# A change to a kernel

A Trainium2 kernel in raw Bass. Each change is traced through the code before it is run; then its result is given, and at the end why.

## The inputs

From the reference program:

~~~python
kernel_name = 'mk_decoder_postln_d2_seqx_r8_5334b3'
~~~

The reference program's inputs, by name, type and shape:

~~~text
x: float32 [16, 128, 256]
ctx_2048: float32 [16, 128, 256]
L0_attn_W: float32 [512, 256]
L0_attn_b: float32 [512]
L0_xattn_ssm_kernel: float32 [16, 256]
L0_xattn_D: float32 [16]
L0_ffn_select_weight: float32 [8, 256, 8]
L0_ffn_select_mean_diff: float32 [8, 256]
L0_ffn_imp_center: float32 [8]
L0_ffn_imp_slope: float32 [8]
L0_ffn_lora_update: float32 [8, 256, 8]
L0_ffn_lora_degen: float32 [8, 256, 8]
L0_ffn_bias_w: float32 [8, 256]
L0_ffn_debias_w: float32 [8, 256]
L1_attn_Wq: float32 [256, 256]
L1_attn_Wk: float32 [64, 256]
L1_attn_Wv: float32 [64, 256]
L1_attn_Wo: float32 [256, 256]
L1_xattn_ln_w: float32 [256]
L1_xattn_ln_b: float32 [256]
L1_xattn_wq: float32 [2048, 256]
L1_xattn_wq_scale: float32 []
L1_xattn_q_in_scale: float32 [256]
L1_xattn_wqx: float32 [2048, 256]
L1_xattn_wqx_scale: float32 []
L1_xattn_qx_in_scale: float32 [256]
L1_xattn_wk: float32 [1024, 256]
L1_xattn_wk_scale: float32 []
L1_xattn_k_in_scale: float32 [256]
L1_xattn_wv: float32 [1024, 256]
L1_xattn_wv_scale: float32 []
L1_xattn_v_in_scale: float32 [256]
L1_xattn_w_kv_x: float32 [2048, 256]
L1_xattn_qln_w: float32 [128]
L1_xattn_qln_b: float32 [128]
L1_xattn_kln_w: float32 [128]
L1_xattn_kln_b: float32 [128]
L1_xattn_qxln_w: float32 [128]
L1_xattn_qxln_b: float32 [128]
L1_xattn_kxln_w: float32 [128]
L1_xattn_kxln_b: float32 [128]
L1_xattn_wproj: float32 [256, 4096]
L1_xattn_proj_w_scale: float32 []
L1_xattn_proj_in_scale: float32 []
L1_xattn_proj_smooth: float32 [4096]
L1_ffn_w_gate: float32 [256, 8]
L1_ffn_w1: float32 [8, 256, 512]
L1_ffn_w3: float32 [8, 256, 512]
L1_ffn_w2: float32 [8, 512, 256]
~~~

## The kernel

This version passes the check below. Parts that the changes do not touch are left out, as marked.

~~~python
import numpy as np
import concourse.bass as bass
from concourse import mybir
from contextlib import ExitStack
F32, F32R, BF16 = mybir.dt.float32, mybir.dt.float32r, mybir.dt.bfloat16
I32, U16 = mybir.dt.int32, mybir.dt.uint16
ACT = mybir.ActivationFunctionType
ALU = mybir.AluOpType
AX = mybir.AxisListType
B, S, C = 16, 128, 256
P = 128
CB = C // P
TOK = B * S
W512 = 512
NTG = TOK // W512
LN_EPS = 1e-5
WARM_UP = 8
CH, CD = 16, 8
NE0, NS0 = 8, 8
SEL, UPD = NE0 * NS0, NE0 * NS0
FW = SEL + UPD + NE0
HQ, HKV, HD = 16, 4, 16
G, D = 8, 128
UW = 4 * D
# ... lines 25 to 29 left out
E, I = 8, 512
IB = I // P
SOFTCAP = 30.0
PIECE = 2
UP_PIECES = 2 * E // PIECE
ROWS = 32
WARM_UNITS, WARM_PRODUCTS, WARM_AT_END, BY_PE = 4, 7, 10, (0, 2, 3, 7)
# ... lines 37 to 46 left out
class Links:
    def __init__(self, eng, sem):
        self.eng, self.sem, self.base, self.n, self.i, self.per = eng, sem, 0, 0, None, 0
# ... lines 50 to 54 left out
    def __call__(self, ins):
        ins.then_inc(self.sem, 1)
# ... lines 57 to 62 left out
        self.b, self.g, self.n, self.peeled, self.b_par, self.turn = b, g, b * per + g, peeled, b_par, turn
    def before(self, k):
        return not self.peeled or self.n >= k
def skewed(eng, outer, per, stages, peel=1):
    def step(b, g, i=None, j=0):
        for stage, lag in stages:
            at, back = (g - lag) % per, -((g - lag) // per)
            if i is not None:
                stage(Unit(i * peel + (j - back), at, per, False, (j - back) % 2, i + (j - back) // 2))
            elif 0 <= b - back < outer:
                stage(Unit(b - back, at, per, True, (b - back) % 2, (b - back) // 2))
    loops = outer // peel - 1
    for b in range(peel):
        for g in range(per):
            step(b, g)
    if loops:
        with eng.Fori(1, loops + 1) as i:
            for j in range(peel):
                for g in range(per):
                    step(None, g, i, j)
    for b in range(peel * (loops + 1), outer):
        for g in range(per):
            step(b, g)
    for g in range(max(lag for _, lag in stages)):
        step(outer + g // per, g % per)
def build(nc, io, stop=99):
    ctx = ExitStack()
    with ctx:
        held = []
        def sem(name):
            held.append(nc.alloc_semaphore(name=name))
            return held[-1]
        def layer(f, *a, **k):
            f(*a, **k, **args)
            nc.clear_and_free_semaphores(list(held))
            held.clear()
            nc.all_engine_barrier()
        def sbuf(c, name, shape, dt):
            return c.enter_context(nc.sbuf_tensor(name, shape, dt))
        X = sbuf(ctx, "X", [P, B, C], F32)
        XT = sbuf(ctx, "XT", [P, CB, TOK], F32)
        small = sbuf(ctx, "small", [P, NSMALL], F32)
        ident = sbuf(ctx, "ident", [P, P], F32)
        row_stats = sbuf(ctx, "row_stats", [P, B, 6], F32)
        ps = [ctx.enter_context(nc.psum_tensor(f"ps{i}", [P, W512], F32)) for i in range(8)]
        def col(name, k=0):
            a = SMALL[name][0] + k
            return small[:, a:a + 1]
# ... lines 111 to 116 left out
        args = dict(nc=nc, io=io, sem=sem, sbuf=sbuf, X=X, XT=XT, small=small, ident=ident, ps=ps,
                    col=col, cols=cols)
        with ExitStack() as conv_ctx:
            ct = sbuf(conv_ctx, "ct", [P, CB, TOK], F32)
            d_ct = nc.alloc_semaphore(name="context_loaded")
            layer(scan_layer, ct, d_ct)
            layer(norm_layer, "n0", from_channels=True)
            layer(conv_layer, ct, d_ct)
        layer(norm_layer, "n1", from_channels=True)
        if stop > 2:
            layer(routed_layer)
        with ExitStack() as quant_ctx:
            quant = Quant(quant_ctx, sbuf) if stop > 3 else None
            with ExitStack() as causal_ctx:
                causal = CausalWeights(causal_ctx, sbuf, nc) if stop > 3 else None
                if stop > 2:
# ... lines 133 to 140 stand in the diff
        if stop > 5:
            experts = Experts(ctx, sbuf, nc, rows_stored)
            layer(gate_layer, experts)
            layer(moe_layer, experts)
            return
        out_done = sem("out_done")
        with nc.Block() as block:
# ... lines 148 to 151 left out
def norm_layer(tag, nc, io, sem, sbuf, X, XT, small, ident, ps, col, cols, from_channels=False,
               back=True, dst=None, eps=LN_EPS, affine=None, through=None, stats=None, early=None):
    dst = X if dst is None else dst
    ctx = ExitStack()
    HB = B // 2
    with ctx:
        st = stats if stats is not None else sbuf(ctx, tag + "_st", [P, B, 6], F32)
        total, diff, var, rstd, shift, power = (sbuf(ctx, f"{tag}_m{k}", [P, B], F32) for k in range(6))
# ... lines 160 to 175 left out
        with nc.Block() as block:
            if through:
                @block.sync
                def _(sp):
                    halves = [slice(half * HB, half * HB + HB) for half in range(2)]
                    for half, h in enumerate(halves):
                        sp.dma_start(X[:, h, :], through[0][half * HB * P:(half + 1) * HB * P, :].rearrange(
                            "(b p) c -> p b c", p=P)).then_inc(d_in[half], 16)
                    for half, h in enumerate(halves):
# ... lines 185 to 193 left out
            def _(pe):
                if from_channels:
                    for b in range(B):
                        for k in range(CB):
                            mm = pe.transpose(tile(b)[:, k * P:(k + 1) * P], XT[:, k, b * S:(b + 1) * S], ident[:, :])
                        if b % 2:
                            mm.then_inc(s_tok, 1)
                if back and not from_channels:
# ... lines 202 to 217 left out
            def _(act):
                if early is not None:
                    early.pack(act)
                def evacuate(tg):
                    for k in range(CB):
                        act.wait_ge(s_back, tg * 2 + k + 1)
                        out, bank = XT[:, k, tg * W512:(tg + 1) * W512], ps[tg * 2 + k][:, :]
                        if affine:
                            ins = act.activation(out, bank, ACT.Identity, bias=col(affine[1], k), scale=col(affine[0], k))
                        else:
                            ins = act.activation(out, bank, ACT.Copy)
                        ins.then_inc(s_free, 1)
                for half in range(2):
                    act.wait_ge(s_shift, half + 1)
                    for b in range(half * HB + BY_DVE, half * HB + HB):
                        act.activation(dst[:, b, :], tile(b), ACT.Identity, bias=shift[:, b:b + 1],
                                       scale=rstd[:, b:b + 1]).then_inc(s_norma, 1)
# ... lines 235 to 241 left out
            def _(pool):
                pool.memset(power[:, :], -0.5).then_inc(s_cst, 1)
                pool.wait_ge(s_cst, 1)
                for half in range(2):
                    h = slice(half * HB, half * HB + HB)
                    pool.wait_ge(s_var, half + 1)
                    pool.tensor_tensor(rstd[:, h], var[:, h], power[:, h], ALU.pow).then_inc(s_rstd, 1)
# ... lines 249 to 251 left out
            def _(dve):
                link = Links(dve, s_link)
                def statistics(half):
                    if through:
                        dve.wait_ge(d_in[half], 16)
                    if stats is None:
                        for b in range(half * HB, half * HB + HB):
                            if from_channels and b % 2 == 0:
                                dve.wait_ge(s_tok, b // 2 + 1)
                            ins = dve.bn_stats(st[:, b, :], tile(b))
# ... lines 262 to 284 left out
def scan_layer(ct, d_ct, nc, io, sem, sbuf, X, XT, small, ident, ps, col, cols):
    ctx = ExitStack()
    with ctx:
# ... lines 288 to 295 left out
        with nc.Block() as block:
# ... lines 297 to 318 left out
            def _(act):
                for tg in range(NTG):
                    if tg >= 2:
                        act.wait_ge(s_scan, 2 * (tg - 1))
                    for m in range(4):
                        act.wait_ge(s_mm, 4 * tg + m + 1)
                        out = (gate if m < CB else val)[:, tg % 2, m % CB, :]
                        act.activation(out, ps[(tg % 2) * 4 + m][:, :], ACT.Sigmoid if m < CB else ACT.Tanh,
                                       bias=col("ab", m)).then_inc(s_act, 1)
            @block.gpsimd
            def _(pool):
                pool.memset(ident[:, :], 0.0).then_inc(s_id, 1)
# ... lines 331 to 352 left out
def conv_layer(ct, d_c, nc, io, sem, sbuf, X, XT, small, ident, ps, col, cols):
    ctx = ExitStack()
    with ctx:
# ... lines 356 to 364 left out
        s_sum, s_mean, s_shift, s_fold = (sem("b_" + n) for n in ("sum", "mean", "shift", "fold"))
# ... lines 366 to 369 left out
        def head(u):
            return u.b * 4 + u.g // 2
        with nc.Block() as block:
# ... lines 373 to 385 left out
            def _(pool):
# ... lines 387 to 391 left out
                def products(u):
# ... lines 393 to 395 left out
                    for k in range(CB):
                        c = ct_v[:, k, half:half + HB, bass.ds(head(u) * CD, CD)]
                        ins = pool.tensor_tensor(kv[:, u.g % 2, k, :].rearrange("p (b j i) -> p b j i", j=CD, i=CD),
                                                 c.unsqueeze(3).to_broadcast([P, HB, CD, CD]),
                                                 c.unsqueeze(2).to_broadcast([P, HB, CD, CD]), ALU.mult)
                    ins.then_inc(s_kv, 1)
                skewed(pool, CH // 4, 8, [(products, 0)])
            @block.tensor
            def _(pe):
                def conv(u):
                    pe.wait_ge(s_kv, u.n + 1)
                    if u.g % 2 == 0:
                        pe.wait_ge(s_tz, head(u) + 1)
# ... lines 409 to 416 left out
            def _(dve):
# ... lines 418 to 424 left out
                def queries(u):
# ... lines 426 to 441 left out
                dve.tensor_tensor(XT[:, :, :], XT[:, :, :], res[:, :, :], ALU.add).then_inc(s_add, 1)
                dve.wait_ge(s_add, 1)
def routed_layer(nc, io, sem, sbuf, X, XT, small, ident, ps, col, cols):
    ctx = ExitStack()
    with ctx:
# ... lines 447 to 449 left out
        pr = sbuf(ctx, "pr", [P, CB, FW], F32)
# ... lines 451 to 468 left out
        s_one, s_pr, s_cm, s_cst, s_mm, s_u, s_z, s_ex, s_mk, s_t, s_te, s_o, s_x, s_link = (
            sem("c_" + n) for n in ("one", "pr", "cm", "cst", "mm", "u", "z", "ex", "mk", "t", "te", "o", "x", "link"))
        def over(a, n):
            return a.unsqueeze(2).to_broadcast([P, B, n])
        with nc.Block() as block:
# ... lines 474 to 484 left out
            def _(pool):
                pool.memset(ones[:, :], 1.0)
                for n in range(NE0):
                    ins = pool.memset(prio[:, n:n + 1], float(NE0 - n))
                ins.then_inc(s_one, 1)
# ... lines 490 to 519 left out
            def _(act):
                for b in range(B):
                    ins = act.activation(sq[:, b, :], X[:, b, :], ACT.Square, accum_out=xx[:, b:b + 1])
                ins.then_inc(s_sq, 1)
                act.wait_ge(s_z, 1)
                act.activation(gt[:, :, :], sc[:, :, :], ACT.Exp, scale=-1.0).then_inc(s_ex, 1)
                for q in range(B // 4):
                    act.wait_ge(s_t, q + 1)
                    act.activation(mkt[:, 4 * q:4 * q + 4, :],
                                   ps[q][0:UPD + NE0, :].rearrange("p (b s) -> p b s", b=4), ACT.Copy).then_inc(s_te, 1)
            @block.vector
            def _(dve):
# ... lines 532 to 540 left out
                dve.tensor_tensor(pr[:, :, SEL + UPD:FW], m, m, ALU.mult).then_inc(s_pr, 1)
# ... lines 542 to 545 left out
                for q in range(B // 2):
# ... lines 547 to 550 left out
                    ins = dve.tensor_copy(xm[:, 2 * q:2 * q + 2, :], bank[:, :, SEL + UPD:FW])
# ... lines 552 to 577 left out
                for h in range(2):
                    bs = slice(h * 8, h * 8 + 8)
                    ins = dve.tensor_tensor(mk[:, bs, 0:UPD].rearrange("p b (n s) -> p b n s", s=NS0),
                                            u_[:, bs, SEL:SEL + UPD].rearrange("p b (n s) -> p b n s", s=NS0),
                                            mk[:, bs, UPD:UPD + NE0].unsqueeze(3).to_broadcast([P, 8, NE0, NS0]), ALU.mult)
                ins.then_inc(s_mk, 1)
# ... lines 584 to 589 left out
class CausalWeights:
    def __init__(self, ctx, sbuf, nc):
        self.wq = sbuf(ctx, "d_wq", [P, CB, C], F32)
        self.wk = sbuf(ctx, "d_wk", [P, CB, P], F32)
        self.wv = sbuf(ctx, "d_wv", [P, CB, HKV * HD], F32)
        self.wo = sbuf(ctx, "d_wo", [P, 2, C], F32)
        self.wide_q = sbuf(ctx, "wide_q", [P, CB, HQ // HKV * P], F32)
        self.wide_k = sbuf(ctx, "wide_k", [P, CB, P], F32)
        self.identb = sbuf(ctx, "identb", [P, P], BF16)
        self.mask = sbuf(ctx, "mask", [P, HQ // HKV, P], BF16)
# ... lines 600 to 602 left out
        self.LOADS = 16 * (3 + HKV)
    def load(self, sp, io):
        for name, dst in (("d_wq", self.wide_q), ("d_wk", self.wide_k), ("d_wv", self.wv)):
            sp.dma_start(dst[:, :, :], io[name].rearrange("(k p) n -> p k n", p=P)).then_inc(self.loaded, 16)
        for h in range(HKV):
            sp.dma_start(self.wo[h * 32:(h + 1) * 32, :, :],
                         io["d_wo"][h * 64:(h + 1) * 64, :].rearrange("(t r) n -> r t n", r=32)).then_inc(self.loaded, 16)
    def pack(self, act):
        act.wait_ge(self.loaded, self.LOADS)
        for k in range(CB):
            for r in range(2):
                wide = self.wide_q[:, k, :].rearrange("p (t r h s) -> p r t h s", t=2, r=2, h=HKV)[:, r, :, :, 0:HD]
                act.activation(self.wq[:, k, :].rearrange("p (t h r d) -> p r t h d", t=2, h=HKV, r=2)[:, r, :, :, :],
                               wide, ACT.Copy).then_inc(self.packed, 1)
        for r in range(2):
            act.activation(self.wk[:, :, :].rearrange("p k (h r d) -> p r k h d", h=HKV, r=2)[:, r, :, :, :],
                           self.wide_k[:, :, :].rearrange("p k (h s) -> p k h s", h=HKV)[:, :, :, 0:HD],
                           ACT.Copy).then_inc(self.packed, 1)
    def fill(self, pool):
# ... lines 622 to 625 left out
        pool.affine_select(out=self.mask[:, :, :], in_=self.mask[:, :, :], compare_op=ALU.is_ge, fill=-1e30,
                           base=0, pattern=[[0, HQ // HKV], [-1, P]], channel_multiplier=1).then_inc(self.filled, 1)
# ... lines 628 to 631 left out
        self.b, self.n, self.par = b, b, b % 2
def causal_layer(held_weights, row_stats, quant, nc, io, sem, sbuf, X, XT, small, ident, ps, col, cols):
    ctx = ExitStack()
    with ctx:
        QB = HQ // HKV
        ROWS = P // HKV
        own = held_weights
        identb, mask, v = own.identb, own.mask, own.v
        side = sbuf(ctx, "side", [P, 2, HKV], F32)
# ... lines 641 to 643 left out
        neg = sbuf(ctx, "neg", [P, 2, HKV, QB], F32)
        pr = sbuf(ctx, "d_pr", [P, 2, HKV, QB, P], F32)
        tot = sbuf(ctx, "d_tot", [P, 2, HKV, QB], F32)
        rec = sbuf(ctx, "rec", [P, 2, HKV, QB], F32)
        pt = sbuf(ctx, "pt_", [P, HKV, 2, 2, P], F32)
        cxt = sbuf(ctx, "cxt", [P, 2, 2, P], F32)
        weights = Weights("sw_", quant, 0, io, sem, sbuf, ctx)
# ... lines 651 to 657 stand in the diff
        def head(u, h):
            return HKV * u.b + h + 1
        def batches(stages):
            for step in range(B + max(lag for _, lag in stages)):
                for stage, lag in stages:
                    if 0 <= step - lag < B:
                        stage(Batch(step - lag))
        with nc.Block() as block:
# ... lines 666 to 670 left out
            def _(pool):
                def normalise(h):
                    def stage(u):
                        pool.wait_ge(s_rc, head(u, h))
                        pool.tensor_tensor(pr[:, u.par, h, :, :], pr[:, u.par, h, :, :],
                                           rec[:, u.par, h, :].unsqueeze(2).to_broadcast([P, QB, P]), ALU.mult
                                           ).then_inc(s_pn, 1)
                    return stage
                def low(u):
                    i = u.b - 4
                    if 0 <= i < PIECES:
# ... lines 682 to 688 stand in the diff
                pe.wait_ge(own.packed, 6)
                pe.wait_ge(own.filled, 2)
                def project(u):
                    x = XT[:, :, u.b * S:(u.b + 1) * S]
                    if u.b >= 1:
                        pe.wait_ge(s_q, u.b)
                        pe.wait_ge(s_k, u.b)
# ... lines 696 to 702 left out
                    for k in range(CB):
                        mm = pe.matmul(bP[:, VALUES:VALUES + HKV * HD], x[:, k, :], own.wv[:, k, :],
                                       start=(k == 0), stop=(k == CB - 1))
                    mm.then_inc(s_mm, 1)
                def masks(heads):
                    def stage(u):
                        for h in heads:
                            if u.b >= 1:
                                pe.wait_ge(s_ex, HKV * (u.b - 1) + h + 1)
                            pe.matmul(bS[h][:, :], identb[:, :], mask[:, :, :].rearrange("p t k -> p (t k)"),
                                      start=True, stop=False)
                    return stage
                def scores(u):
                    pe.wait_ge(s_q, u.b + 1)
                    pe.wait_ge(s_k, u.b + 1)
                    for t in range(2):
                        for h in range(HKV):
                            mm = pe.matmul(bS[h][:, t * C:(t + 1) * C], qt[rows(h), u.par, t, :],
                                           kd[rows(h), u.par, :, :].rearrange("p r k -> p (r k)"), start=False, stop=(t == 1))
                    mm.then_inc(s_s, 1)
# ... lines 723 to 737 stand in the diff
                        for h in range(HKV):
                            mm = pe.matmul(bF[rows(h), 0:C], v[:, u.b % 3, :, :].rearrange("p r n -> p (r n)")[
                                :, r * P + h * ROWS:r * P + (h + 1) * ROWS], pt[:, h, :, r, :], start=(r == 0), stop=(r == 1))
                    mm.then_inc(s_c, 1)
                def out(u):
                    pe.wait_ge(s_cc, u.b + 1)
# ... lines 744 to 751 stand in the diff
                def values(u):
                    act.wait_ge(s_mm, u.b + 1)
                    act.wait_ge(s_q, u.b + 1)
                    if u.b >= 3:
                        act.wait_ge(s_c, u.b - 2)
                    act.activation(v[:, u.b % 3, :, 0:P].rearrange("p r (h s) -> p r h s", h=HKV)[:, :, :, 0:HD],
                                   bP[:, VALUES:VALUES + HKV * HD].rearrange("p (h d) -> p h d", h=HKV).unsqueeze(1)
                                   .to_broadcast([P, 2, HKV, HD]), ACT.Copy).then_inc(s_v, 1)
                def exps(u):
# ... lines 761 to 767 stand in the diff
                        ins.then_inc(s_ex, 1)
                def high(u):
                    i = u.b - 4
                    if 0 <= i < PIECES:
# ... lines 772 to 778 stand in the diff
                                  ).then_inc(s_side, 1)
                dve.wait_ge(s_side, 1)
                dve.tensor_reduce(side1[:, :], side[:, :, :], AX.X, ALU.add).then_inc(s_side, 1)
                quant.constants(dve, col, cols)
                dve.wait_ge(s_side, 2)
                def queries(u):
                    if u.b >= 2:
                        dve.wait_ge(s_s, u.b - 1)
                    dve.tensor_scalar(qt[:, u.par, :, :].rearrange("p t s -> p (t s)"), bP[:, 0:C], float(HD) ** -0.5, None,
                                      ALU.mult).then_inc(s_q, 1)
                def keys(u):
# ... lines 790 to 794 left out
                def maximum(h):
                    def stage(u):
                        dve.wait_ge(s_s, u.b + 1)
                        dve.tensor_reduce(neg[:, u.par, h, :], bS[h][:, :].rearrange("p (t k) -> p t k", t=QB),
                                          AX.X, ALU.max, negate=True).then_inc(s_mx, 1)
                    return stage
                def reciprocal(h):
                    def stage(u):
                        dve.wait_ge(s_ex, head(u, h))
                        if u.b >= 2:
                            dve.wait_ge(s_pn, HKV * (u.b - 2) + h + 1)
                        dve.reciprocal(rec[:, u.par, h, :], tot[:, u.par, h, :]).then_inc(s_rc, 1)
# ... lines 807 to 817 stand in the diff
                        dve.wait_ge(s_o, u.b - 1)
                    dve.tensor_copy(cxt[:, u.par, :, :].rearrange("p t s -> p (t s)"), bF[:, 0:C]).then_inc(s_cc, 1)
                def residual(u):
                    dve.wait_ge(s_o, u.b + 1)
# ... lines 822 to 831 stand in the diff
    total = sbuf(ctx, "head_sums", [P, 2, PIECES, 4], F32)
    for w in range(2 * PAIRS):
        cross, p = divmod(w, PAIRS)
        act.dma_start(st[:, w, :, :], io["wcross" if cross else "wself"][2 * p:2 * p + 2, :, :].rearrange(
            "g (k p) n -> p (g k) n", p=P)).then_inc(d_raw[w], 16)
    for j, (si, sw) in enumerate((("sq", "wsq"), ("sk", "wsk"), ("sv", "wsv"), ("sqx", "wsqx"))):
        act.activation(fold[:, j, :], cols(si), ACT.Copy, scale=col(sw)).then_inc(s_fold, 1)
    act.wait_ge(s_fold, 4)
    heads = [(i, h) for i in range(PIECES) for h in range(4 if i < CB else 2)]
    for w in range(2 * PAIRS):
        cross = w // PAIRS
        act.wait_ge(d_raw[w], 16)
        for i, h in heads:
            x = st[:, w, i, h * D:(h + 1) * D]
            j = 1 if i >= CB else 3 if cross else 0
            scale = 1.0 if cross and i >= CB else fold[:, j, i % CB:i % CB + 1]
            act.activation(x, x, ACT.Copy, scale=scale, accum_out=total[:, w % 2, i, h:h + 1]).then_inc(s_sum, 1)
        for i in range(CB, PIECES):
            if not cross:
                x = st[:, w, i, 2 * D:UW]
                act.activation(x, x, ACT.Copy, scale=fold[:, 2, i % CB:i % CB + 1]).then_inc(s_shift, 1)
        act.wait_ge(s_sum, len(heads) * (w + 1))
        act.activation(total[:, w % 2, 0:CB, :], total[:, w % 2, 0:CB, :], ACT.Copy, scale=-1.0 / D).then_inc(s_mean, 1)
        act.activation(total[:, w % 2, CB:PIECES, 0:2], total[:, w % 2, CB:PIECES, 0:2], ACT.Copy, scale=-1.0 / D
                       ).then_inc(s_mean, 1)
        act.wait_ge(s_mean, 2 * w + 2)
# ... lines 858 to 863 left out
class Weights:
    def __init__(self, tag, quant, first, io, sem, sbuf, ctx):
        self.quant, self.first, self.io = quant, first, io
# ... lines 867 to 870 left out
    def count(self, w, i, pieces=PIECES):
        return (w - self.first) * pieces + i + 1
# ... lines 873 to 876 left out
    def load(self, sp, w):
        if w > self.first:
            sp.wait_ge(self.s_lo, self.count(w - 1, PIECES - 1))
        sp.dma_start(self.st[:, :, :], self.io["centred"][w, :, :, :]).then_inc(self.d_w, 16)
    def load_rows(self, sp, w):
        if w > self.first:
# ... lines 883 to 886 left out
    def high(self, act, w, i):
        act.wait_ge(self.d_w, 16 * (w - self.first) + 16)
        act.activation(self.quant.whi[:, w % 2, i // CB, i % CB, :], self.raw(w, i), ACT.Copy).then_inc(self.s_hi, 1)
    def low(self, pool, w, i):
        pool.wait_ge(self.s_hi, self.count(w, i))
        pool.tensor_tensor(self.quant.wlo[:, w % 2, i // CB, i % CB, :], self.raw(w, i),
                           self.quant.whi[:, w % 2, i // CB, i % CB, :].bitcast(F32), ALU.subtract).then_inc(self.s_lo, 1)
    def rows_high(self, act, w, i):
        act.wait_ge(self.d_p, 16 * (w - self.first) + 16)
        act.activation(self.quant.phi[:, w % 2, i, :, :], self.raw_rows(w, i), ACT.Copy).then_inc(self.s_phi, 1)
    def rows_low(self, pool, w, i):
        pool.wait_ge(self.s_phi, self.count(w, i, 2))
        pool.tensor_tensor(self.quant.plo[:, w % 2, i, :, :], self.raw_rows(w, i),
                           self.quant.phi[:, w % 2, i, :, :].bitcast(F32), ALU.subtract).then_inc(self.s_plo, 1)
class Quant:
# ... lines 902 to 910 left out
    def constants(self, dve, col, cols):
        for j, si in enumerate(("sq", "sk", "sv", "sqx")):
            dve.reciprocal(self.inv[:, j, :], cols(si))
        dve.reciprocal(self.invsm[:, :], cols("smooth"))
        dve.tensor_scalar(self.pscale[:, :], col("pin"), col("pw"), None, ALU.mult)
        for h, names in enumerate((("qw", "qb", "kw", "kb"), ("qxw", "qxb", "kxw", "kxb"))):
            for j, name in enumerate(names):
                k = (float(D) ** -0.5 if j < 2 else 1.0) * (1.0 if j % 2 else float(D) ** 0.5)
                ins = dve.tensor_scalar(self.aff[:, h, j:j + 1], col(name), k, None, ALU.mult)
        return ins
def quant_layer(row_stats, quant, rows_stored, nc, io, sem, sbuf, **args):
    args = dict(nc=nc, io=io, sem=sem, sbuf=sbuf, **args)
    XT, cols, col = args["XT"], args["cols"], args["col"]
# ... lines 924 to 932 stand in the diff
def round_codes(ctx, xq, quant, nc, io, sem, sbuf, X, XT, small, ident, ps, col, cols):
    N = 4 * CB
    TILES = TOK // W512
    BY_ACT = TILES // 2
    HALF = TOK // 2
    y = sbuf(ctx, "y0", [P, 3, TOK], BF16)
    p2 = sbuf(ctx, "p20", [P, 2, TOK], BF16)
# ... lines 940 to 942 left out
    s_y, s_clamp, s_power, s_magic, s_signs, s_z, s_acted, s_copied = (
        sem("e_" + n) for n in ("y", "clamp", "power", "magic", "signs", "z", "acted", "copied"))
# ... lines 945 to 948 left out
    with nc.Block() as block:
# ... lines 950 to 972 left out
        def _(act):
            def scaled(n):
                if n >= 3:
                    act.wait_ge(s_z, (n - 2) * TILES)
                act.activation(y[:, n % 3, :], XT[:, n % CB, :], ACT.Copy,
                               scale=quant.inv[:, n // CB, n % CB:n % CB + 1]).then_inc(s_y, 1)
            scaled(0)
            scaled(1)
            for n in range(N):
                if n + 2 < N:
                    scaled(n + 2)
                for q in range(BY_ACT):
                    act.wait_ge(s_z, n * TILES + q + 1)
                    act.activation(code(n, q), bank(n, q), ACT.Copy).then_inc(s_acted, 1)
            act.wait_ge(s_acted, N * BY_ACT)
        @block.vector
        def _(dve):
            halves = [slice(h * HALF, (h + 1) * HALF) for h in range(2)]
            def round_up(n):
# ... lines 992 to 994 left out
                for i, h in enumerate(halves):
                    dve.wait_ge(s_clamp, 2 * n + i + 1)
                    dve.tensor_scalar(p2[:, n % 2, h].bitcast(U16), y[:, n % 3, h].bitcast(U16), 0x7F80, None,
                                      ALU.bitwise_and).then_inc(s_power, 1)
                if n >= 2:
                    dve.wait_ge(s_z, (n - 1) * TILES)
                for i, h in enumerate(halves):
                    dve.wait_ge(s_power, 2 * n + i + 1)
# ... lines 1003 to 1018 left out
        self.slot, self.par, self.place = self.w % 2, n % 2, n % 4
# ... lines 1020 to 1022 left out
    for step in range(units + max(lag for _, lag in stages)):
        for stage, lag in stages:
            if 0 <= step - lag < units:
                stage(Pair(step - lag))
def attention(xq, row_stats, quant, rows_stored, nc, io, sem, sbuf, X, XT, small, ident, ps, col, cols):
    ctx = ExitStack()
    QW = 2 * D
    HEADS = 4
# ... lines 1031 to 1036 left out
    with ctx:
# ... lines 1038 to 1047 left out
        pt = spare[:, 6 * UW:8 * UW].rearrange("p (i n) -> p i n", i=2)
        qkt = sbuf(ctx, "qkt", [P, 2, HEADS + 2, S], F32)
        neg = sbuf(ctx, "neg_", [P, 2, HEADS], F32)
        pr = sbuf(ctx, "pr_", [P, 2, HEADS, S], F32)
# ... lines 1052 to 1057 left out
        mean_var = sbuf(ctx, "row_mean_var", [P, B, 2], F32)
        spread = sbuf(ctx, "row_spread", [P, B], F32)
        scale = sbuf(ctx, "row_scale", [P, B], F32)
        s_row, s_mean, s_spread, s_scale, s_normed = (sem("u_" + n) for n in ("row", "mean", "spread", "scale", "normed"))
# ... lines 1062 to 1064 left out
        (s_cst, s_chi, s_clo, s_q, s_kv, s_stat, s_var, s_rstd, s_qn, s_kvn, s_tq, s_tk, s_qt, s_kt, s_sc, s_neg,
         s_ex, s_rec, s_pn, s_tp, s_pt, s_o, s_y, s_yc, s_p2, s_m, s_t, s_z, s_w, s_x) = (sem(f"u_{n}") for n in names)
# ... lines 1067 to 1069 left out
        def context(u, after):
# ... lines 1071 to 1075 left out
        with nc.Block() as block:
            @block.sync
            def _(sp):
# ... lines 1079 to 1082 left out
                def load_context(u):
# ... lines 1084 to 1088 left out
                    sp.dma_start(raw[:, b % 4, :, :], io["ctxT"].rearrange("(k p) n -> p k n", p=P)[
                        :, :, b * S:(b + 1) * S]).then_inc(d_c[b % 4], 16)
                def store_rows(u):
                    if not u.last:
                        return
                    sp.wait_ge(s_normed, u.b + 1)
                    for name in ("rows_x", "sums"):
                        sp.dma_start(io[name][u.b * S:(u.b + 1) * S, :], X[:, u.b, :]).then_inc(rows_stored, 16)
                in_steps([(load_weights, 0), (load_context, 0), (store_rows, 7)])
            @block.tensor
            def _(pe):
                pe.wait_ge(s_cst, 3)
                def queries(u):
# ... lines 1102 to 1145 left out
                def scores(u):
# ... lines 1147 to 1154 left out
                def turn_p(u):
# ... lines 1156 to 1160 left out
                    mm.then_inc(s_tp, 1)
                def values(u):
# ... lines 1163 to 1191 left out
            def _(act):
                def context_high(u):
# ... lines 1194 to 1198 left out
                    act.activation(columns(CHI, b), raw[:, b % 4, :, :], ACT.Copy).then_inc(s_chi, 1)
# ... lines 1200 to 1210 left out
                def turned_q(u):
# ... lines 1212 to 1215 left out
                    act.activation(qkt[:, u.par, 0:HEADS, :], bTQ[:, :].rearrange("p (h s) -> p h s", h=HEADS),
                                   ACT.Identity, bias=a[:, 1:2], scale=a[:, 0:1]).then_inc(s_qt, 1)
                def turned_k(u):
# ... lines 1219 to 1222 left out
                    act.activation(qkt[:, u.par, HEADS:HEADS + 2, :], bTK[:, 0:2 * S].rearrange("p (h s) -> p h s", h=2),
                                   ACT.Identity, bias=a[:, 3:4], scale=a[:, 2:3]).then_inc(s_kt, 1)
                def exps(u):
# ... lines 1226 to 1228 left out
                    for h in range(HEADS):
                        ins = act.activation(pr[:, u.par, h, :], bS[:, h * S:(h + 1) * S], ACT.Exp,
# ... lines 1231 to 1237 left out
                def scaled(u):
# ... lines 1239 to 1241 left out
                    for h in range(HEADS):
                        head = HEADS * u.w + h
                        ins = act.activation(y[:, u.par, h * S:(h + 1) * S], bO[:, h * S:(h + 1) * S], ACT.Copy,
                                             scale=invsm[:, head:head + 1])
# ... lines 1246 to 1248 left out
            def _(pool):
# ... lines 1250 to 1280 left out
                def normalise(u):
                    pool.wait_ge(s_rec, u.n + 1)
                    pool.tensor_tensor(pr[:, u.par, :, :], pr[:, u.par, :, :],
                                       rec[:, u.par, :].unsqueeze(2).to_broadcast([P, HEADS, S]), ALU.mult).then_inc(s_pn, 1)
# ... lines 1285 to 1299 left out
            def _(dve):
# ... lines 1301 to 1338 left out
                def power(u):
# ... lines 1340 to 1357 left out
                def row_moments(u):
                    if u.last:
                        dve.wait_ge(s_row, u.b + 1)
                        dve.bn_aggr(mean_var[:, u.b, :], row_stats[:, u.b, :]).then_inc(s_mean, 1)
                def row_normed(u):
                    if u.last:
                        dve.wait_ge(s_scale, u.b + 1)
                        dve.tensor_scalar(X[:, u.b, :], X[:, u.b, :], mean_var[:, u.b, 0:1], scale[:, u.b:u.b + 1],
                                          ALU.subtract, ALU.mult).then_inc(s_normed, 1)
# ... lines 1367 to 1372 left out
        self.low = sbuf(ctx, "w_low", [P, 2, E, 2 * I], F32R)
        self.high = sbuf(ctx, "w_high", [P, 2, E, 2 * I], F32R)
# ... lines 1375 to 1452 left out
def moe_layer(experts, nc, io, sem, sbuf, X, XT, small, ident, ps, col, cols):
    ctx = ExitStack()
    NT = moe_tiles()
    low, high, w2 = experts.low, experts.high, experts.w2
# ... lines 1457 to 1459 left out
    with ctx:
# ... lines 1461 to 1463 left out
        for n, inner in ((B, E),) * 7 + ((E, B), (1, E * B), (1, P), (1, P), (NT + 1, E), (1, P)) + ((CHUNK, NT),) * 2 + (
                (CHUNK, 2 * NT),) * 2:
# ... lines 1466 to 1469 left out
        at_tile, values = buf[13:15], buf[15:17]
# ... lines 1471 to 1487 left out
        row = sbuf(ctx, "f_row", [P, 2, B], F32)
# ... lines 1489 to 1505 left out
        stats = sbuf(ctx, "f_stats", [P, B, 6], F32)
        mean_var = sbuf(ctx, "f_mean_var", [P, B, 2], F32)
        fall, spread_, power, rstd, shift = (sbuf(ctx, "f_" + n, [P, B], F32) for n in ("fall", "spread", "power", "rstd", "shift"))
        s_stats, s_mean, s_fall, s_rstd, s_shift, s_by_act, s_by_dve = (sem("f_" + n) for n in (
# ... lines 1510 to 1516 left out
        turns = ps[1:5]
# ... lines 1518 to 1522 left out
        def chunks(q):
            i, e = experts.place(q)
            first = BY_PE.index(q) * PIECE * CB
            return [(first + n * CB + k, (i, e.start + n, slice(k * I, (k + 1) * I))) for n in range(PIECE) for k in range(CB)]
        with nc.Block() as block:
# ... lines 1528 to 1544 left out
            def _(pe):
                def subtract(q):
# ... lines 1547 to 1623 left out
            def _(act):
                act.activation(minus[:, :], ident[:, :], ACT.Copy, scale=-1.0).then_inc(s_minus, 1)
                logits = ps[6][:, :].rearrange("p (i j e) -> p j i e", i=4, e=ROWS)[:, :, :, 0:E]
                act.activation(lg[:, :, :].rearrange("p (j i) e -> p j i e", i=4), logits, ACT.Tanh,
                               scale=1.0 / SOFTCAP).then_inc(s_th, 1)
# ... lines 1629 to 1659 left out
                for q in range(QUARTERS):
                    act.wait_ge(s_shift, q + 1)
                    for b in by_act(q):
                        act.activation(X[:, b, :], X[:, b, :], ACT.Identity, bias=shift[:, b:b + 1],
                                       scale=rstd[:, b:b + 1]).then_inc(s_by_act, 1)
                act.wait_ge(s_by_act, sum(len(by_act(q)) for q in range(QUARTERS)))
            @block.gpsimd
            def _(pool):
                pool.iota(token_i[:, :], pattern=[[P, B]], base=-TOK, channel_multiplier=1).then_inc(s_token, 1)
                for n in range(E):
                    ins = pool.memset(prio[:, n:n + 1], float(E - n))
# ... lines 1671 to 1705 left out
            def _(dve):
# ... lines 1707 to 1803 left out
                def moments(q):
# ... lines 1805 to 1808 left out
                    for b in range(4 * q, 4 * q + 4):
                        ins = dve.bn_aggr(mean_var[:, b, :], stats[:, b, :])
# ... lines 1811 to 1822 left out
def _launch_arrays(i):
# ... lines 1824 to 1837 left out
    ctx = a["ctx_2048"].reshape(TOK, C)
# ... lines 1839 to 1847 left out
    QB, PAD = HQ // HKV, P // HKV
# ... lines 1849 to 1878 left out
~~~

## The check

Each version is built for the chip and then run in the instruction-level simulator with its race detector on. The run must end, and the outputs must be finite and agree with the reference within bounds. A version can fail by a data race, a semaphore race, a deadlock, NaN or inf, wrong values, a read of memory that it has not written, or a refusal by the build. The simulator fills memory that was never written with NaN and refuses most reads of bytes that still belong to an earlier tile. The race detector takes semaphore waits and drains, with what follows from them, as order. Queue order serves between TensorE's matmuls and transposes, except in the row-tile case below; on another engine it does not order a compute instruction's write after an earlier compute instruction's read, whatever the distance. It also counts as data races, when nothing orders them, two engines on one PSUM bank and 32-partition quadrant, reads included; two matmuls from different row tiles of one tiling mode into one bank and quadrant; and two Pool instructions in which different Q7 cores both read or both write the same 16 partitions, the cores being counted from each operand's start partition. A wait on an engine's compute instruction covers its earlier compute instructions. Most reads of SBUF or PSUM bytes last written under another tensor's name are refused, padding included.

## Change 1, to the kernel above

~~~diff
--- before.py
+++ after.py
@@ -133,8 +133,6 @@
                     layer(norm_layer, "n2", early=causal)
                 if stop > 3:
                     layer(causal_layer, causal, row_stats, quant)
-            if stop > 3:
-                layer(norm_layer, "n3", back=False, stats=row_stats)
             if stop > 4:
                 rows_stored = nc.alloc_semaphore(name="rows_stored")
                 layer(quant_layer, row_stats, quant, rows_stored)
@@ -651,7 +649,17 @@
         (s_side, s_mm, s_k, s_q, s_v, s_s, s_mx, s_ex, s_rc, s_pn, s_tp, s_cp, s_c, s_cc, s_o,
          s_x) = (sem("d_" + n) for n in ("side", "mm", "k", "q", "v", "s", "mx", "ex", "rc", "pn",
                                          "tp", "cp", "c", "cc", "o", "x"))
+        mean_var = sbuf(ctx, "d_mean_var", [P, B, 2], F32)
+        first, second = (sbuf(ctx, "d_" + n, [P, B], F32) for n in ("first", "second"))
+        power = sbuf(ctx, "d_power", [P, 1], F32)
+        lnx = sbuf(ctx, "d_lnx", [P, 2, C], F32)
+        s_row, s_mean, s_power, s_step, s_first, s_second, s_normed, s_lnx = (sem("d_" + n) for n in (
+            "row", "mean", "power", "step", "first", "second", "normed", "lnx"))
         bP, bS, bT, bF = ps[0], ps[1:5], ps[5:7], ps[7]
+        ROW = HKV
+        turns = [(h, step - lag) for step in range(B + 6) for h, lag in ((2, 3), (3, 3), (ROW, 6), (0, 2), (1, 2))
+                 if 0 <= step - lag < B]
+        turn_no = {turn: i for i, turn in enumerate(turns)}
         KEYS, VALUES = C, C + P
         def rows(h):
             return slice(h * ROWS, (h + 1) * ROWS)
@@ -682,7 +690,23 @@
                         weights.low(pool, 0, i)
                     elif PIECES <= i < PIECES + 2:
                         weights.rows_low(pool, 0, i - PIECES)
-                batches([(low, 1)] + [(normalise(h), 2) for h in range(HKV)])
+                def deviations(u):
+                    pool.wait_ge(s_mean, u.b + 1)
+                    r, q, variance = first[:, u.b:u.b + 1], second[:, u.b:u.b + 1], mean_var[:, u.b, 1:2]
+                    pool.tensor_scalar(r, variance, LN_EPS, None, ALU.add).then_inc(s_step, 1)
+                    pool.wait_ge(s_step, 4 * u.b + 1)
+                    pool.tensor_tensor(r, r, power[:, :], ALU.pow).then_inc(s_first, 1)
+                    pool.wait_ge(s_first, u.b + 1)
+                    pool.tensor_tensor(q, variance, r, ALU.mult).then_inc(s_step, 1)
+                    pool.wait_ge(s_step, 4 * u.b + 2)
+                    pool.tensor_tensor(q, q, r, ALU.mult).then_inc(s_step, 1)
+                    pool.wait_ge(s_step, 4 * u.b + 3)
+                    pool.tensor_scalar(q, q, LN_EPS, None, ALU.add).then_inc(s_step, 1)
+                    pool.wait_ge(s_step, 4 * u.b + 4)
+                    pool.tensor_tensor(q, q, power[:, :], ALU.pow).then_inc(s_second, 1)
+                pool.memset(power[:, :], -0.5).then_inc(s_power, 1)
+                pool.wait_ge(s_power, 1)
+                batches([(deviations, 4), (low, 1)] + [(normalise(h), 2) for h in range(HKV)])
             @block.tensor
             def _(pe):
                 pe.wait_ge(own.loaded, own.LOADS)
@@ -723,15 +747,23 @@
                 def turn(heads):
                     def stage(u):
                         for h in heads:
+                            n = turn_no[h, u.b]
                             pe.wait_ge(s_pn, head(u, h))
-                            if head(u, h) > 2:
-                                pe.wait_ge(s_cp, head(u, h) - 2)
+                            if n >= 2:
+                                pe.wait_ge(s_cp, n - 1)
                             for t in range(QB):
-                                mm = pe.transpose(bT[h % 2][:, t * P:(t + 1) * P], pr[:, u.par, h, t, :], ident[:, :])
+                                mm = pe.transpose(bT[n % 2][:, t * P:(t + 1) * P], pr[:, u.par, h, t, :], ident[:, :])
                             mm.then_inc(s_tp, 1)
                     return stage
+                def turn_row(u):
+                    n = turn_no[ROW, u.b]
+                    pe.wait_ge(s_lnx, u.b + 1)
+                    pe.wait_ge(s_cp, n - 1)
+                    for k in range(CB):
+                        mm = pe.transpose(bT[n % 2][:, k * P:(k + 1) * P], lnx[:, u.par, k * P:(k + 1) * P], ident[:, :])
+                    mm.then_inc(s_tp, 1)
                 def context(u):
-                    pe.wait_ge(s_cp, head(u, HKV - 1))
+                    pe.wait_ge(s_cp, turn_no[HKV - 1, u.b] + 1)
                     if u.b >= 1:
                         pe.wait_ge(s_x, u.b)
                     for r in range(2):
@@ -744,8 +776,8 @@
                     for t in range(2):
                         mm = pe.matmul(bF[:, C:2 * C], cxt[:, u.par, t, :], own.wo[:, t, :], start=(t == 0), stop=(t == 1))
                     mm.then_inc(s_o, 1)
-                batches([(scores, 2), (turn((2, 3)), 3), (project, 0), (context, 3), (turn((0,)), 2), (masks((0,)), 1), (out, 3),
-                         (turn((1,)), 2), (masks((1, 2, 3)), 1)])
+                batches([(scores, 2), (turn((2, 3)), 3), (project, 0), (turn_row, 6), (context, 3), (turn((0,)), 2), (masks((0, 1)), 1), (out, 3),
+                         (masks((2,)), 1), (turn((1,)), 2), (masks((3,)), 1)])
             @block.scalar
             def _(act):
                 act.wait_ge(own.zeroed, 3)
@@ -761,7 +793,7 @@
                     for h in range(HKV):
                         act.wait_ge(s_mx, head(u, h))
                         if u.b >= 2:
-                            act.wait_ge(s_tp, HKV * (u.b - 2) + h + 1)
+                            act.wait_ge(s_tp, turn_no[h, u.b - 2] + 1)
                         for t in range(QB):
                             ins = act.activation(pr[:, u.par, h, t, :], bS[h][:, t * P:(t + 1) * P], ACT.Exp,
                                                  bias=neg[:, u.par, h, t:t + 1], accum_out=tot[:, u.par, h, t:t + 1])
@@ -772,7 +804,13 @@
                         weights.high(act, 0, i)
                     elif PIECES <= i < PIECES + 2:
                         weights.rows_high(act, 0, i - PIECES)
-                batches([(values, 1), (high, 1), (exps, 2)])
+                def rows_scaled(u):
+                    act.wait_ge(s_normed, u.b + 1)
+                    act.wait_ge(s_second, u.b + 1)
+                    if u.b >= 2:
+                        act.wait_ge(s_tp, turn_no[ROW, u.b - 2] + 1)
+                    act.activation(lnx[:, u.par, :], X[:, u.b, :], ACT.Copy, scale=second[:, u.b:u.b + 1]).then_inc(s_lnx, 1)
+                batches([(values, 1), (rows_scaled, 5), (high, 1), (exps, 2)])
             @block.vector
             def _(dve):
                 dve.tensor_reduce(side[:, :, :], ident[:, :].rearrange("p (h r d) -> p r h d", h=HKV, r=2), AX.X, ALU.add
@@ -807,11 +845,26 @@
                     return stage
                 def turned(h):
                     def stage(u):
-                        dve.wait_ge(s_tp, head(u, h))
+                        n = turn_no[h, u.b]
+                        dve.wait_ge(s_tp, n + 1)
                         if u.b >= 1:
                             dve.wait_ge(s_c, u.b)
-                        dve.tensor_copy(pt[:, h, :, :, :].rearrange("p t r s -> p (t r s)"), bT[h % 2][:, :]).then_inc(s_cp, 1)
+                        dve.tensor_copy(pt[:, h, :, :, :].rearrange("p t r s -> p (t r s)"), bT[n % 2][:, :]).then_inc(s_cp, 1)
                     return stage
+                def turned_row(u):
+                    n = turn_no[ROW, u.b]
+                    dve.wait_ge(s_tp, n + 1)
+                    for k in range(CB):
+                        ins = dve.tensor_scalar(XT[:, k, u.b * S:(u.b + 1) * S], bT[n % 2][:, k * P:(k + 1) * P],
+                                                col("lnw", k), col("lnb", k), ALU.mult, ALU.add)
+                    ins.then_inc(s_cp, 1)
+                def row_moments(u):
+                    dve.wait_ge(s_row, u.b + 1)
+                    dve.bn_aggr(mean_var[:, u.b, :], row_stats[:, u.b, :]).then_inc(s_mean, 1)
+                def row_normed(u):
+                    dve.wait_ge(s_first, u.b + 1)
+                    dve.tensor_scalar(X[:, u.b, :], X[:, u.b, :], mean_var[:, u.b, 0:1], first[:, u.b:u.b + 1],
+                                      ALU.subtract, ALU.mult).then_inc(s_normed, 1)
                 def context(u):
                     dve.wait_ge(s_c, u.b + 1)
                     if u.b >= 2:
@@ -822,10 +875,11 @@
                     dve.tensor_tensor(X[:, u.b, :], X[:, u.b, :], bF[:, C:2 * C], ALU.add).then_inc(s_x, 1)
                 def statistics(u):
                     dve.wait_ge(s_x, u.b + 1)
-                    dve.bn_stats(row_stats[:, u.b, :], X[:, u.b, :])
-                batches([(maximum(0), 2), (turned(2), 3), (maximum(1), 2), (turned(3), 3), (maximum(2), 2), (reciprocal(0), 2),
-                         (maximum(3), 2), (keys, 0), (queries, 0), (reciprocal(1), 2), (context, 3), (turned(0), 2), (reciprocal(2), 2),
+                    dve.bn_stats(row_stats[:, u.b, :], X[:, u.b, :]).then_inc(s_row, 1)
+                batches([(row_moments, 4), (row_normed, 5), (maximum(0), 2), (turned(2), 3), (maximum(1), 2), (turned(3), 3), (maximum(2), 2), (reciprocal(0), 2),
+                         (maximum(3), 2), (keys, 0), (queries, 0), (turned_row, 6), (reciprocal(1), 2), (context, 3), (turned(0), 2), (reciprocal(2), 2),
                          (residual, 3), (statistics, 3), (turned(1), 2), (reciprocal(3), 2)])
+                dve.wait_ge(s_cp, len(turns))
 def centre_weights(ctx, act, d_raw, d_centred, s_sum, s_mean, s_shift, s_fold, io, sbuf, col, cols):
     st = sbuf(ctx, "raw_weights", [P, 2 * PAIRS, PIECES, UW], F32)
     fold = sbuf(ctx, "fold", [P, 4, CB], F32)
@@ -924,9 +978,6 @@
     ctx = ExitStack()
     with ctx:
         xq = sbuf(ctx, "xq", [P, 4, CB, TOK], F32R)
-        with ExitStack() as inner:
-            lnx = sbuf(inner, "lnx", [P, B, C], F32)
-            norm_layer("ln", dst=lnx, affine=("lnw", "lnb"), **args)
         with ExitStack() as inner:
             round_codes(inner, xq, quant, **args)
         attention(xq, row_stats, quant, rows_stored, **args)
~~~

### Trace

1. The hunks, in order.
- `build` loses the `n3` norm.
- `causal_layer` gains `mean_var`, `first`, `second`, `power` and `lnx [P,2,C]`, eight semaphores, and the table `turns`/`turn_no`.
- Pool gains `deviations` (lag 4) and a memset of `power`.
- PE: `turn` picks `bT[n % 2]` by turn number, `turn_row` (lag 6) is new, `context` waits by turn number, and the masks are regrouped.
- ACT: the `exps` wait on `s_tp` is renumbered, and `rows_scaled` (lag 5) is new.
- DVE: `turned` is renumbered; `turned_row` (6), `row_moments` (4), `row_normed` (5), an increment on `bn_stats` and a final `s_cp` wait are new.
- `quant_layer` loses the `ln` norm.

2. Does `turns` match the issue order on PE and DVE? Each step of the table lists (2, lag 3), (3, 3), (ROW, 6), (0, 2), (1, 2). PE's stage list has `turn((2, 3)), 3`, then `turn_row, 6`, then `turn((0,)), 2`, then `turn((1,)), 2`. DVE has `turned(2)`, `turned(3)`, `turned_row`, `turned(0)`, `turned(1)`. All three agree. Step 2 gives (0,0)=0 and (1,0)=1; step 3 gives n=2..5, step 4 gives 6..9, step 5 gives 10..13. Step 6 gives (2,3)=14, (3,3)=15, (ROW,0)=16, (0,4)=17, (1,4)=18. The last is (ROW,15) at step 21, n=79. The table range `B + 6` equals what `batches` walks at maximum lag 6.

3. Are the two `bT` banks handed over correctly? Turn n waits `s_cp` >= n-1, so copies 0..n-2 are done, and copy n-2 was the last reader of `bT[n % 2]`. `turned` and `turned_row` wait `s_tp` >= n+1. With n=16 in bank 0, PE waits 15, which is copy 14, also bank 0. With n=18, PE waits 17, which is `turned_row` of n=16. DVE reads one bank while PE writes the other, so the PSUM skill page's bank-by-quadrant collision rule is kept. `turn_row` has no guard on n, but its first n is 16.

4. `context` waits `turn_no[3, b] + 1`. Heads 0 and 1 of b turn at step b+2, and 2 and 3 at step b+3, so (3,b) is the last of its four; for b=0 the wait is 4. `pt` is rewritten by `turned` after `s_c` >= b. For b=1, head 0, at step 3, PE's `context(0)` precedes `turn((0,))`, so that wait can be met.

5. `exps` rewrites `pr[u.par, h]`. Its wait `turn_no[h, u.b - 2] + 1` names exactly the transpose that read it: u=2, h=3 needs turn 3, that is value 4, issued at step 3, before `exps(2)` at step 4. `tot` of the same parity is covered as well, because that turn waited `s_pn`, which followed `s_rc`.

6. Can the regrouped masks deadlock? `masks((0, 1))` at step s waits `s_ex` of batch s-2, heads 0 and 1. Those need `maximum(0)` and `maximum(1)`, which DVE issues before `context` and `residual`. Between them stands `turned(2)`, lag 3, which needs PE's `turn((2, 3))`, issued earlier in the step. `out` afterwards waits `s_cc` from DVE's `context`, preceded by `reciprocal(1)`, which needs only `exps` head 1. `masks((2,))` needs `maximum(2)`, also early; `masks((3,))` needs `maximum(3)`. The bank `bS[h]` is rewritten only after `s_ex` for that head, and `exps` waited `s_mx`, so both readers are finished. `scores(u)` is still a step after all masks of u.

7. The moments chain. `statistics(u)` at step u+3 increments `s_row`; `row_moments` at u+4 waits u+1 and increments `s_mean`. Pool's `deviations` at u+4 waits `s_mean`. Its `s_step` increments are the add, the first product, the second product and the second add: four per batch. The waits 4b+1 .. 4b+4 follow each; for b=0 they are 1, 2, 3, 4, for b=15 they are 61..64. The `pow` into r is covered by `s_first` >= b+1 before the product reads r. All Pool operands are SBUF starting at partition 0, so each Q7 core keeps its own 16 partitions. `power` is written and waited through `s_power`.

8. Does `row_normed` race on X? It waits `s_first` >= u+1, which follows `s_mean`, which follows `s_row`, which follows `s_x`. The bn_stats read, the residual write and the bn_aggr output are all completed. The Vector skill page says the drain between DVE operations is no visibility fence; the round trip through Pool supplies one here.

9. `rows_scaled` at u+5 waits `s_normed` and `s_second`, so X and the pointer scale are written. From u=2 it waits the ROW turn of u-2: for u=2 that is `turn_no[ROW,0]+1` = 17, PE step 6, while ACT is at step 7. `lnx` is double buffered by `u.par`, and `turn_row` waits `s_lnx` >= u+1.

10. Is there a cycle over four engines? At step s, DVE's `row_normed(s-5)` needs Pool's step s-1, whose `deviations` come first and need DVE's step s-1 start. ACT's `rows_scaled(s-5)` needs that `row_normed` and Pool step s-1. PE's `turn_row(s-6)` needs ACT step s-1. `turned_row` needs PE before `context`, and nothing before it on PE waits for a later DVE item of the step. Every dependence points back, so none closes. At the tail, Pool ends at step 19, ACT at 20, PE and DVE at 21.

11. `turned_row` overwrites `XT` columns of u at step u+6, while `project(u)` read them at step u on PE. The `s_tp` increment of a later PE transpose is waited, covering the earlier PE reads. Its operands are one PSUM tensor and two fp32 `[P,1]` scalars, which is legal on DVE. All 16 batches and both k are written, so `round_codes` reads a complete XT after the layer barrier.

12. Values. The removed `n3` gave X=(x-mean)·(var+eps)^-½, now `row_normed`. The removed `ln` normalised that: its mean is zero and its variance var·r², so `second` = (var·r²+eps)^-½ matches up to rounding. The affine `lnw`, `lnb` runs per channel after the transpose, as `affine` did. `row_stats` was only read by `n3`, and its contents are unchanged. `lnx` in `quant_layer` has no further printed user.

13. Ends and names. Every new semaphore's last value is waited, among them `s_lnx` by PE, `s_second` and `s_normed` by ACT, `s_row` by DVE; so is that of `s_cp`, by `dve.wait_ge(s_cp, len(turns))` at 80. SBUF growth is about 2.3 KiB. `d_power` and `d_first` name both a tensor and a semaphore; the Trainium skill does not say whether that matters, and tensors and semaphores are separate allocations in the printed code.

14. Weighing: no fault was found. The riskiest new access is the in-place `row_normed` on X, closed by `dve.wait_ge(s_first, u.b + 1)`; next is the shared `bT` pair, closed by `pe.wait_ge(s_cp, n - 1)`. What remains is the unseen lines of `project` and `keys`, should they hold an old `s_cp` or `s_tp` count. The forecast is a pass.

Verdict before the run: it passes the check (chance of passing: 87 in 100).

### Result

The version passed the check. It also gave the right result on a Trainium2 chip.

## Why change 1 passed

A near version deadlocked:

~~~text
DeadlockException: Deadlock detected!
simulate(): machine quiescent with 17 timeline(s) still parked — deadlock:
  core 0 I-2262: parked on SemWait { wait: SyncWait { sync_type: semaphore, id: 107, ant_name: Some("sw_hi"), wait_mode: sem_ge_imm, wait_value: Some(1), wait_reg: None }, receive_overhead_ns: 35 }
  core 0 I-2787: parked on SemWait { wait: SyncWait { sync_type: semaphore, id: 120, ant_name: Some("d_pn"), wait_mode: sem_ge_imm, wait_value: Some(13), wait_reg: None }, receive_overhead_ns: 12 }
[cut]
~~~

From that version to this one:

~~~diff
--- before.py
+++ after.py
@@ -877,6 +877,6 @@
                     dve.wait_ge(s_x, u.b + 1)
                     dve.bn_stats(row_stats[:, u.b, :], X[:, u.b, :]).then_inc(s_row, 1)
-                batches([(row_moments, 4), (maximum(0), 2), (turned(2), 3), (maximum(1), 2), (turned(3), 3), (maximum(2), 2), (reciprocal(0), 2),
-                         (maximum(3), 2), (keys, 0), (queries, 0), (row_normed, 5), (turned_row, 6), (reciprocal(1), 2), (context, 3), (turned(0), 2), (reciprocal(2), 2),
+                batches([(row_moments, 4), (row_normed, 5), (maximum(0), 2), (turned(2), 3), (maximum(1), 2), (turned(3), 3), (maximum(2), 2), (reciprocal(0), 2),
+                         (maximum(3), 2), (keys, 0), (queries, 0), (turned_row, 6), (reciprocal(1), 2), (context, 3), (turned(0), 2), (reciprocal(2), 2),
                          (residual, 3), (statistics, 3), (turned(1), 2), (reciprocal(3), 2)])
                 dve.wait_ge(s_cp, len(turns))
~~~

The place most easily broken is the issue order in DVE's batch list. `rows_scaled` is second in ACT's list, at lag 5, ahead of `(exps, 2)`, and begins with `act.wait_ge(s_normed, u.b + 1)`. DVE's `reciprocal(0)` at lag 2 begins with `dve.wait_ge(s_ex, head(u, h))`, which `exps` raises in the same step. So `row_normed` must come ahead of `reciprocal(0)` on DVE. `batches([(row_moments, 4), (row_normed, 5), (maximum(0), 2), ...` does that.

The near version has `(row_normed, 5)` after `(queries, 0)`, behind `reciprocal(0)`. At step 5 `rows_scaled` of batch 0 waits for `row_normed`, that one queues behind `reciprocal(0)` of batch 3, and that waits for `exps` of batch 3, queued behind `rows_scaled`.

The message fits. `sw_hi` at 1 is Pool's `weights.low` for piece 0, at step 5 (`i = u.b - 4`); ACT's `high` is behind `rows_scaled`. `d_pn` at 13 is `head(3, 0)` = 4·3+0+1, likely PE's `turn((0,))`; its `normalise(0)` sits behind `low` on Pool. The ACT and DVE waits are not in the printed part.

The rule, taken from the code and message: each engine waits in its own program order, so a cycle through queued waits stops all.

The trace in hindsight. The forecast was right. Step 10 decided it, but it did not name the order of `row_normed` and `reciprocal(0)`. Its "Every dependence points back" is false: `rows_scaled` needs `row_normed`, and `reciprocal(0)` needs `exps`, within one step; only the list order keeps the cycle open. Step 6's "needs only exps head 1" is false: `reciprocal` also has `dve.wait_ge(s_pn, HKV * (u.b - 2) + h + 1)` from u=2. Step 12's "only read by `n3`" is false: `row_moments` in `attention` also reads `row_stats`.

Steps 6 and 10 lean on left-out lines of `project`, which stands ahead of `turn_row` and the masks on PE. The result settles step 14's doubt about old counts, and step 13's about shared names, which also include `d_second` and `d_lnx`.

To carry over. When stages are added to several engines' in-order batch lists, check for each wait on a value of the same step that the raising stage stands, on its engine, before every stage that waits on the waiter's later work.
